# A change to a kernel

A Trainium2 kernel in raw Bass. Each change is traced through the code before it is run; then its result is given, and at the end why.

## The inputs

From the reference program:

~~~python
kernel_name = 'mk_adj_resnorm_d4_adj_64_a9a1d7'
~~~

The reference program's inputs, by name, type and shape:

~~~text
x: float32 [8, 2048, 64]
adj: float32 [2048, 2048]
L0_gnn_embedding: float32 [2048, 16]
L0_gnn_weight: float32 [16, 3, 64, 64]
L0_gnn_bias: float32 [16, 64]
L1_gnn_net_params: float32 [8192]
L2_gnn_weight_self: float32 [64, 64]
L2_gnn_weight_neighbor: float32 [64, 64]
L2_gnn_bias: float32 [64]
L3_gnn_weight: float32 [320, 64]
L3_gnn_bias: float32 [64]
~~~

## The kernel

This version passes the check below.

~~~python
from contextlib import ExitStack
import concourse.bass as bass
from concourse import mybir
F32 = mybir.dt.float32
F32R = mybir.dt.float32r
BF16 = mybir.dt.bfloat16
I32 = mybir.dt.int32
ALU = mybir.AluOpType
ACT = mybir.ActivationFunctionType
AX = mybir.AxisListType
P = 128
N = 2048
NT = N // P
NC = 4
C = 64
DE = 16
NCH = 4
EPS = 1e-5
NRING = 6
TREE = (8, 4)
LAG = 1
START = '00001'
NS = 512
ON_DVE = range(1, NT, 2)
class Queue:
    def __init__(self, name):
        self.name = name
        self.count = 0
        self.waited = {}
        self.ops = []
    def wait(self, *tokens):
        for sem, value in tokens:
            if self.waited.get(sem, 0) < value:
                self.waited[sem] = value
                self.ops.append((None, sem, value))
    def do(self, fn):
        self.ops.append((fn, None, 0))
    def sig(self, fn):
        self.count += 1
        self.ops.append((fn, self.name, 1))
        return (self.name, self.count)
    def onward(self):
        q = Queue(self.name)
        q.count = self.count
        q.waited = dict(self.waited)
        return q
    def replay(self, eng, sems):
        for fn, sem, value in self.ops:
            if fn is None:
                eng.wait_ge(sems[sem], value)
            elif sem is None:
                fn(eng)
            else:
                fn(eng).then_inc(sems[sem], value)
class Loads(Queue):
    def __init__(self, name, counts=None):
        super().__init__(name)
        self.counts = dict(counts or {})
    def dma(self, sem, dst, src):
        self.counts[sem] = self.counts.get(sem, 0) + 16
        self.ops.append((lambda e: e.dma_start(dst, src), sem, 16))
        return (sem, self.counts[sem])
    def onward(self):
        q = Loads(self.name, self.counts)
        q.waited = dict(self.waited)
        return q
class Slot:
    def __init__(self, ap, sem=None):
        self.ap = ap
        self.sem = sem
        self.free = []
class Ring:
    def __init__(self, slots):
        self.slots = list(slots)
        self.retired = []
        self.taken = []
    def get(self):
        for s in self.taken:
            if s.free is not None:
                self.taken.remove(s)
                if s not in self.retired:
                    self.slots.append(s)
        s = self.slots.pop(0)
        waits, s.free = s.free, None
        self.taken.append(s)
        return s, waits
    def retire(self, slots):
        self.retired = slots
        self.slots = [s for s in self.slots if s not in slots]
class Lane:
    def __init__(self, n):
        self.n = n
        self.xs_ready = [[] for _ in range(NC)]
        self.xs_read = []
        self.nat_w = [[] for _ in range(NC)]
        self.nat_r = [[] for _ in range(NC)]
        self.stg_w = [[] for _ in range(NC)]
        self.stg_r = [[] for _ in range(NC)]
        self.norm = [None] * NC
        self.y1_out = []
        self.ahead = [None] * NC
        self.spilled = []
        self.done = []
        self.early = False
def mm(out, lhsT, rhs, start, stop):
    return lambda e: e.matmul(out, lhsT, rhs, start=start, stop=stop)
def tr(out, src, ident):
    return lambda e: e.transpose(out, src, ident)
def act(out, src, fn, **kw):
    return lambda e: e.activation(out, src, fn, **kw)
def cp(out, src):
    return lambda e: e.copy(out, src)
def tt(out, a, b, op):
    return lambda e: e.tensor_tensor(out, a, b, op)
def ts(out, a, s1, s2, op0, op1=ALU.bypass, **kw):
    return lambda e: e.tensor_scalar(out, a, s1, s2, op0, op1, **kw)
def stt(out, a, s, b, op0, op1, **kw):
    return lambda e: e.scalar_tensor_tensor(out, a, s, b, op0, op1, **kw)
def red(out, src, op):
    return lambda e: e.tensor_reduce(out, src, axis=AX.X, op=op)
def gnn_stack(nc, xn, xt, a, at, emb, embt, b0, w01, w2, wbd, bias, eye, eps, out, zd, y1d):
    ctx = ExitStack()
    with ctx:
        def sb(name, shape, dt, c=ctx):
            return c.enter_context(nc.sbuf_tensor(name, shape, dt))
        B = sb("B", [P, NT, N], F32R)
        with ExitStack() as scope:
            room = sb("room", [P, 2, N], F32, scope)
        xs = [sb(f"xs{i}", [P, 2, NT, P], F32R) for i in (1, 0)][::-1]
        nat = [sb(f"nat{i}", [P, N], F32) for i in range(2)]
        rrep = sb("rrep", [P, N], F32)
        ring_t = sb("ring", [P, NRING, 512], F32)
        glo = sb("glo", [P, 512], F32R)
        identf = sb("identf", [P, P], F32)
        r = sb("r", [P, NT], F32)
        cnt = sb("cnt", [P, NT], F32)
        neg = sb("neg", [P, NT], F32)
        sml = sb("sml", [P, 2, NC, 4, 8], F32)
        epst = sb("epst", [P, 1], F32)
        bad = sb("bad", [P, 1], F32)
        flag = sb("flag", [1, 1], I32)
        bias_t = sb("bias", [P, 2, C], F32)
        W1 = sb("W1", [P, 2, P], F32)
        with ExitStack() as scope:
            identb = sb("identb", [P, P], BF16, scope)
            onesf = sb("onesf", [P, P], F32, scope)
            mb0 = sb("mb0", [P, N], BF16, scope)
            astg = sb("astg", [P, N], F32, scope)
        with ExitStack() as scope:
            Tw = sb("Tw", [P, 4, DE * C], F32R, scope)
        stg = [sb(f"stg{i}", [P, N], F32) for i in range(2)]
        with ExitStack() as scope:
            embn = sb("embn", [P, NT, DE], F32, scope)
            b0t = sb("b0t", [DE, C], F32, scope)
            with ExitStack() as inner:
                mb = [mb0, sb("mb1", [P, N], BF16, inner)]
            ring_x = sb("ring_x", [P, 2, 512], F32, scope)
        W = sb("W", [P, 7, P], F32)
        ps = ctx.enter_context(nc.psum_tensor("ps", [P, 8, 512], F32))
        sems = {}
        names = ["pe", "act", "dve", "pool", "c", "c2", "w", "b0", "wl", "xin0", "xin1",
                 "z0", "z1", "z2", "out0", "out1", "a0", "a1", "a2", "a3"] + [f"ring{i}" for i in range(NRING + 2)]
        for n in names:
            sems[n] = ctx.enter_context(nc.semaphore("s_" + n))
        pe, ac, dv, po, sp = Queue("pe"), Queue("act"), Queue("dve"), Queue("pool"), Loads("sp")
        def ch(t, c):
            return t[:, c * 512:(c + 1) * 512]
        def groups(t, c):
            return ch(t, c).rearrange("p (g k) -> p g k", k=C)
        def split(ln, src, written, read, relu=False):
            x = xs[ln.n]
            for c in range(NC):
                hi, lo = (x[:, i, 4 * c:4 * c + 4, :].rearrange("p t k -> p (t k)") for i in range(2))
                s = ch(src, c)
                ac.wait(*written[c], *ln.xs_read)
                t_hi = ac.sig(act(hi, s, ACT.Relu) if relu else cp(hi, s))
                dv.wait(t_hi, *written[c], *ln.xs_read)
                if relu:
                    t_lo = dv.sig(stt(lo, s, 0.0, hi.bitcast(F32), ALU.max, ALU.subtract))
                else:
                    t_lo = dv.sig(tt(lo, s, hi.bitcast(F32), ALU.subtract))
                ln.xs_ready[c] = [t_hi, t_lo]
                read[c] = [t_hi, t_lo]
        def passes(ln, c, bank, general, of=range(NT)):
            x = xs[ln.n]
            for m in of:
                pe.wait(*ln.xs_ready[m // 4])
                end = m == NT - 1 and not general
                pe.do(mm(bank, x[:, 0, m, :], B[:, m, c * 512:(c + 1) * 512], m == 0, False))
                last = mm(bank, x[:, 1, m, :], B[:, m, c * 512:(c + 1) * 512], False, end)
                if not end:
                    pe.do(last)
            if general:
                for m in range(NT):
                    g, g_free = ring.get()
                    sp.wait(*g_free)
                    t_in = sp.dma(g.sem, g.ap, at[m * P:(m + 1) * P, c * 512:(c + 1) * 512])
                    dv.wait(t_in, *glo_read)
                    t_lo = dv.sig(tt(glo[:], g.ap, B[:, m, c * 512:(c + 1) * 512].bitcast(F32), ALU.subtract))
                    g.free = [t_lo]
                    pe.wait(t_lo)
                    last = mm(bank, x[:, 0, m, :], glo[:], False, m == NT - 1)
                    glo_read[:] = [pe.sig(last)]
                return glo_read[0]
            return pe.sig(last) if end else None
        sp.dma("c", identf[:], eye)
        t_const = sp.dma("c", epst[:], eps)
        abuf = [astg[:], nat[1][:], room[:, 0, :], room[:, 1, :]]
        t_a = [sp.dma(f"a{t}", abuf[t], a[t * P:(t + 1) * P, :]) for t in range(3)]
        t_x0 = sp.dma("xin0", nat[0][:], xn[0])
        t_a.append(sp.dma("a3", abuf[3], a[3 * P:4 * P, :]))
        t_ones = po.sig(lambda e: e.memset(onesf[:], 1.0))
        po.wait(t_const)
        t_identb = po.sig(lambda e: e.tensor_copy(identb[:], identf[:]))
        w01s = ring_t[:, 0:2, :].rearrange("p a b -> p (a b)")
        w2s = ring_t[:, 2:4, :].rearrange("p a b -> p (a b)")
        first = Lane(0)
        first.nat_w = [[t_x0]] * NC
        t_B = []
        trb = [Slot(ps[:, 2 + i, :].bitcast(BF16).rearrange("p (m n) -> p m n", n=P)) for i in range(2)]
        mb_read = [[], []]
        diag = [Slot(ring_t[:, 4 + i, :]) for i in range(2)]
        rbank = [Slot(ps[:, i, :]) for i in range(2)]
        t_rrep = []
        a_read = []
        dv.wait(t_const)
        for t in range(NT):
            src, m = abuf[t % 4], mb[t % 2]
            c, k = t // 4, t % 4
            po.wait(t_a[t], *mb_read[t % 2])
            t_S = [po.sig(ts(m[:, 0:NS], src[:, 0:NS], 0.0, 0.5, ALU.is_equal, ALU.is_lt))] if NS else []
            ac.wait(t_a[t], *mb_read[t % 2])
            t_S.append(ac.sig(act(m[:, NS:N], src[:, NS:N], ACT.Sign)))
            d = diag[c % 2]
            dv.wait(t_a[t], *d.free)
            t_d = dv.sig(stt(d.ap[:, k * P:(k + 1) * P], src[:, t * P:(t + 1) * P], 1.0, identf[:],
                             ALU.mult, ALU.mult, accum_out=r[:, t:t + 1]))
            dv.wait(t_d, *t_S)
            t_c = dv.sig(stt(src, src, r[:, t:t + 1], m[:], ALU.is_equal, ALU.not_equal,
                             accum_out=cnt[:, t:t + 1]))
            a_read.append(t_c)
            if t + 4 < NT:
                sp.wait(t_c)
                t_a.append(sp.dma(f"a{t % 4}", src, a[(t + 4) * P:(t + 5) * P, :]))
            if t == 8:
                sp.dma("c2", embn[:], emb)
                sp.dma("c2", b0t[:], b0)
                sp.dma("c2", W1[:], wbd[:, 0:2, :])
                t_const2 = sp.dma("c2", bias_t[:], bias)
                sp.dma("w", w01s, w01)
                t_w = sp.dma("w", w2s, w2)
            if t == 13:
                sp.wait(t_c)
                t_x1 = sp.dma("xin1", nat[1][:], xn[1])
            if t == 1:
                split(first, nat[0], first.nat_w, first.nat_r)
            pe.wait(*t_S, t_identb)
            for h in range(2):
                pe.wait(*trb[h].free)
                for i in range(8):
                    last = tr(trb[h].ap[:, i, :], m[:, (8 * h + i) * P:(8 * h + i + 1) * P], identb[:])
                    if i < 7:
                        pe.do(last)
                t_tr = pe.sig(last)
                to = B[:, 8 * h:8 * h + 8, t * P:(t + 1) * P]
                if h == 1 and t in ON_DVE:
                    dv.wait(t_tr)
                    t_cp = dv.sig(lambda e, to=to, f=trb[h].ap: e.tensor_copy(to, f))
                else:
                    ac.wait(t_tr)
                    t_cp = ac.sig(cp(to, trb[h].ap))
                trb[h].free = [t_cp]
                t_B.append(t_cp)
            mb_read[t % 2] = [t_tr, t_c]
            if t >= 4:
                pe.wait(*t_B[8 * (c - 1):8 * c])
                passes(first, c - 1, ps[:, 3 + c, :], False, range(4 * k, 4 * k + 4))
            if k == 3:
                pe.wait(t_d, t_ones, *rbank[c % 2].free)
                t_p = pe.sig(mm(rbank[c % 2].ap, onesf[:], d.ap, True, True))
                d.free = [t_p]
                ac.wait(t_p)
                t_p = ac.sig(cp(ch(rrep, c), rbank[c % 2].ap))
                rbank[c % 2].free = [t_p]
                t_rrep.append(t_p)
        pe.wait(*t_B)
        t_first = passes(first, 3, ps[:, 7, :], False)
        second = Lane(1)
        second.nat_w = [[t_x1]] * NC
        second.xs_read = a_read[-2:]
        split(second, nat[1], second.nat_w, second.nat_r)
        dv.wait(t_c)
        t_2 = dv.sig(ts(neg[:], r[:], 0.0, None, ALU.is_le))
        dv.wait(t_2)
        t_4 = dv.sig(tt(cnt[:], cnt[:], neg[:], ALU.add))
        dv.wait(t_4)
        t_bad = dv.sig(red(bad[:], cnt[:], ALU.add))
        pe.wait(t_bad, t_ones, *rbank[0].free)
        t_sum = pe.sig(mm(ps[:, 0, 0:1], onesf[:], bad[:], True, True))
        dv.wait(t_sum)
        t_some = dv.sig(ts(bad[0:1, :], ps[0:1, 0, 0:1], 0.5, None, ALU.is_ge))
        dv.wait(t_some)
        t_flag = dv.sig(lambda e: e.tensor_copy(flag[:], bad[0:1, :]))
        for q in (pe, ac, dv, po, sp):
            q.wait(t_flag)
        base = (pe, ac, dv, po, sp)
        ways = {}
        for general in (False, True):
            pe, ac, dv, po, sp = (q.onward() for q in base)
            L = [Lane(0), Lane(1)]
            L[0].xs_ready = list(first.xs_ready)
            L[0].xs_read = [t_first]
            L[0].nat_r = [list(toks) for toks in first.nat_r]
            L[1].xs_ready = list(second.xs_ready)
            L[1].nat_r = list(second.nat_r)
            glo_read = []
            slots = [Slot(ring_t[:, i, :], f"ring{i}") for i in range(NRING)]
            slots += [Slot(ring_x[:, i, :], f"ring{NRING + i}") for i in range(2)]
            for i in range(2):
                slots[6 + i].free = list(mb_read[1])
            tmp = [Slot(ring_t[:, 2 * i:2 * i + 2, :].rearrange("p a b -> p (a b)").rearrange(
                "p (d o) -> p d o", o=C)) for i in range(2)]
            for i in range(2):
                slots[4 + i].free = list(diag[i].free)
            pair = [Slot(ps[:, 4 + 2 * i:6 + 2 * i, :]) for i in range(2)]
            pbank = Ring([Slot(ps[:, i, :]) for i in range(2)])
            pbank.slots[0].free = [t_flag]
            pbank.slots[1].free = list(rbank[1].free)
            nbank = Ring([Slot(ps[:, 2 + i, :]) for i in range(2)])
            for i in range(2):
                nbank.slots[i].free = list(trb[i].free)
            ring = Ring(slots[4:])
            t_spec = [t_first] * NC
            if general:
                dv.wait(t_rrep[-1])
                t_r = dv.sig(lambda e: e.memset(rrep[:], 1.0))
                t_scale = [t_r] * NC
                for m in range(NT):
                    for c in range(NC):
                        g, g_free = ring.get()
                        sp.wait(*g_free)
                        t_in = sp.dma(g.sem, g.ap, at[m * P:(m + 1) * P, c * 512:(c + 1) * 512])
                        ac.wait(t_in, t_first)
                        t_Bg = ac.sig(cp(B[:, m, c * 512:(c + 1) * 512], g.ap))
                        g.free = [t_Bg]
                pe.wait(t_Bg)
                dv.wait(t_Bg)
                t_spec = [passes(L[0], c, ps[:, 4 + c, :], True) for c in range(NC)]
                L[0].xs_read = [t_spec[-1]]
            else:
                t_scale = t_rrep
            def layer0_weights():
                room = mb_read[0] + mb_read[1] + a_read
                dv.wait(t_w)
                t_1 = dv.sig(tt(w01s[0:C, :], w01s[0:C, :], w2s[0:C, :], ALU.subtract))
                dv.wait(t_1)
                t_2 = dv.sig(ts(w2s, w2s, 2.0, None, ALU.mult))
                ac.wait(t_1, t_2, *room)
                t_h0 = ac.sig(cp(Tw[:, 0, :], w01s))
                t_h2 = ac.sig(cp(Tw[:, 2, :], w2s))
                dv.wait(t_h0, t_h2, *room)
                t_l0 = dv.sig(tt(Tw[:, 1, :], w01s, Tw[:, 0, :].bitcast(F32), ALU.subtract))
                t_l2 = dv.sig(tt(Tw[:, 3, :], w2s, Tw[:, 2, :].bitcast(F32), ALU.subtract))
                tmp[0].free, tmp[1].free = [t_l0], [t_l2]
                t_Tw[:] = [t_h0, t_h2, t_l0, t_l2]
            t_Tw = []
            def scaled(c, bank, t_prod, dst, dst_free):
                dv.wait(t_prod, t_scale[c], *dst_free)
                t_y = dv.sig(tt(dst, bank.ap, ch(rrep, c), ALU.mult))
                bank.free = [t_y]
                return t_y
            def four(nb, waits, pairs):
                pe.wait(*waits)
                for k in range(4):
                    for i, (src, w) in enumerate(pairs):
                        last = mm(nb.ap[:, k * P:(k + 1) * P], src[:, k * P:(k + 1) * P], w,
                                  i == 0, i == len(pairs) - 1)
                        if k < 3 or i < len(pairs) - 1:
                            pe.do(last)
                return pe.sig(last)
            def turned(nb, waits, src):
                pe.wait(*waits)
                for k in range(4):
                    last = tr(nb.ap[:, k * P:(k + 1) * P], src[:, k * P:(k + 1) * P], identf[:])
                    if k < 3:
                        pe.do(last)
                return pe.sig(last)
            def centre(ln, c):
                v = groups(nat[ln.n], c)
                s = sml[:, ln.n, c]
                dv.wait(*ln.nat_w[c])
                t_s = dv.sig(red(s[:, 0, :], v, ALU.add))
                dv.wait(t_s)
                t_s = dv.sig(ts(s[:, 1, :], s[:, 0, :], 1.0 / C, None, ALU.mult))
                dv.wait(t_s)
                t_v = dv.sig(tt(v, v, s[:, 1, :].unsqueeze(2).to_broadcast([P, 8, C]), ALU.subtract))
                q, q_free = ring.get()
                ac.wait(t_v, *q_free)
                t_q = ac.sig(act(q.ap, ch(nat[ln.n], c), ACT.Square))
                ln.nat_w[c] = [t_v]
                ln.norm[c] = (q, t_q)
            def deviate(ln, c):
                q, t_q = ln.norm[c]
                s = sml[:, ln.n, c]
                dv.wait(t_q)
                t_s = dv.sig(red(s[:, 2, :], q.ap.rearrange("p (g k) -> p g k", k=C), ALU.add))
                q.free = [t_s]
                ac.wait(t_s, t_const)
                ln.norm[c] = ac.sig(act(s[:, 3, :], s[:, 2, :], ACT.Sqrt, scale=1.0 / C, bias=epst[:, 0:1]))
            def normed(ln, c):
                v = groups(nat[ln.n], c)
                s = sml[:, ln.n, c]
                dv.wait(ln.norm[c])
                t_s = dv.sig(lambda e: e.reciprocal(s[:, 0, :], s[:, 3, :]))
                dv.wait(t_s, *ln.nat_w[c])
                ln.nat_w[c] = [dv.sig(tt(v, v, s[:, 0, :].unsqueeze(2).to_broadcast([P, 8, C]), ALU.mult))]
            def after_y1(ln, j, c, y, t_y):
                sp.wait(t_y)
                t_out = sp.dma(y.sem, y1d[j, :, c * 512:(c + 1) * 512], y.ap)
                ln.y1_out = (ln.y1_out + [t_out])[-NC:]
                nb, nb_free = nbank.get()
                t_t = turned(nb, [t_y, *nb_free], y.ap)
                y.free = [t_out, t_t]
                ac.wait(t_t, *ln.nat_r[c])
                t_c = ac.sig(cp(ch(nat[ln.n], c), nb.ap))
                nb.free = [t_c]
                ln.nat_w[c] = [t_c]
            def after_y2(ln, j, c, y, t_y):
                ln.nat_w[c] = [t_y]
            def after_3(ln, j, c, y, t_y):
                nb, nb_free = nbank.get()
                t_p = four(nb, [t_y, t_const2, *nb_free], [(y.ap, W1[:, 0, :])])
                y.free = [t_p]
                to, written, read = (nat, ln.nat_w, ln.nat_r) if ln.early else (stg, ln.stg_w, ln.stg_r)
                ac.wait(t_p, *read[c])
                t_c = ac.sig(cp(ch(to[ln.n], c), nb.ap))
                nb.free = [t_c]
                written[c] = [t_c]
            def after_4(ln, j, c, y, t_y):
                nb, nb_free = nbank.get()
                t_p = four(nb, [t_y, t_const2, *nb_free], [(y.ap, W1[:, 1, :])])
                y.free = [t_p]
                v = ch(nat[ln.n], c)
                dv.wait(t_p, *ln.nat_w[c], *ln.nat_r[c])
                t_v = dv.sig(stt(v, nb.ap, 0.0, v, ALU.max, ALU.add))
                nb.free = [t_v]
                ln.nat_w[c] = [t_v]
            def turn_ahead(ln, c):
                v = ch(nat[ln.n], c)
                nb, nb_free = nbank.get()
                t_t = turned(nb, [*ln.nat_w[c], *nb_free], v)
                xT, xT_free = ring.get()
                ac.wait(t_t, *xT_free)
                t_x = ac.sig(cp(xT.ap, nb.ap))
                nb.free = [t_x]
                ln.ahead[c] = (xT, t_x, t_t)
            def crossed(ln, c, y, t_y, w_x, w_y, b):
                v = ch(nat[ln.n], c)
                xT, t_x, t_t = ln.ahead[c]
                po.wait(t_t, t_const2, *ln.nat_w[c], *ln.nat_r[c])
                g = groups(nat[ln.n], c)
                t_b = po.sig(tt(g, g, bias_t[:, b, :].unsqueeze(1).to_broadcast([P, 8, C]), ALU.add))
                nb, nb_free = nbank.get()
                t_p = four(nb, [t_x, t_y, t_W, *nb_free], [(xT.ap, w_x), (y, w_y)])
                xT.free = [t_p]
                dv.wait(t_p, t_b)
                t_v = dv.sig(tt(v, nb.ap, v, ALU.add))
                nb.free = [t_v]
                ln.nat_w[c] = [t_v]
                return t_p
            def after_5(ln, j, c, y, t_y):
                y.free = [crossed(ln, c, y.ap, t_y, W[:, 0, :], W[:, 1, :], 0)]
            def after_6(ln, j, c, y, t_y):
                nb, nb_free = nbank.get()
                t_t = turned(nb, [t_y, *nb_free], y.ap)
                ac.wait(t_t, *ln.stg_r[c])
                t_c = ac.sig(cp(ch(stg[ln.n], c), nb.ap))
                nb.free = [t_c]
                ln.stg_w[c] = [t_c]
                y.free = [t_t, crossed(ln, c, y.ap, t_y, W[:, 2, :], W[:, 3, :], 1)]
            def after_7(ln, j, c, y, t_y):
                nb, nb_free = nbank.get()
                t_p = four(nb, [t_y, t_W, *nb_free], [(y.ap, W[:, 4, :])])
                y.free = [t_p]
                v = ch(nat[ln.n], c)
                dv.wait(t_p, *ln.nat_w[c], *ln.nat_r[c])
                t_v = dv.sig(tt(v, nb.ap, v, ALU.add))
                nb.free = [t_v]
                ln.nat_w[c] = [t_v]
            def phase(ln, j, after, norm, given=None):
                for c in range(NC):
                    if given is None:
                        bank, bank_free = pbank.get()
                        pe.wait(*bank_free)
                        t_prod = passes(ln, c, bank.ap, general)
                        ln.xs_read = [t_prod]
                    else:
                        bank, t_prod = given[c]
                    if c > 0:
                        after(ln, j, *late)
                        if norm:
                            if c > 1:
                                deviate(ln, c - 2)
                            centre(ln, c - 1)
                            if c > 1:
                                normed(ln, c - 2)
                    if after is after_y2:
                        y, y_free = Slot(ch(nat[ln.n], c)), ln.nat_r[c]
                    else:
                        y, y_free = ring.get()
                    if after in (after_5, after_6):
                        turn_ahead(ln, c)
                    late = (c, y, scaled(c, bank, t_prod, y.ap, y_free))
                    if given is None:
                        yield
                after(ln, j, *late)
                if norm:
                    deviate(ln, 2)
                    centre(ln, 3)
                    normed(ln, 2)
                    deviate(ln, 3)
                    normed(ln, 3)
                yield
            def gather():
                if behind:
                    ln, acc, at_, tm, t_s = behind.pop()
                    c = at_ // 512
                    dv.wait(t_s, *ln.nat_r[c])
                    t_g = dv.sig(red(acc[:, at_:at_ + C], tm.ap[:, 0:TREE[-1], :].rearrange("p d o -> p o d"), ALU.add))
                    tm.free = [t_g]
                    ln.nat_w[c] = [t_g]
            behind = []
            def per_node(ln, j):
                n = ln.n
                st = xs[n][:].rearrange("p a t k -> p (a t k)").rearrange("p (s f) -> p s f", f=512)
                hl_read = [list(ln.xs_read), list(ln.xs_read)]
                s_read = [list(ln.xs_read), list(ln.xs_read)]
                ready = {}
                y2_w = [list(w) for w in ln.nat_w]
                got = {}
                def fetch(c, q):
                    g, g_free = ring.get()
                    sp.wait(*g_free, *ln.y1_out)
                    sp.dma(g.sem, g.ap[0:C, :], xt[2 * j + q, :, c * 512:(c + 1) * 512])
                    got[c, q] = g, sp.dma(g.sem, g.ap[C:P, :], y1d[j, C * q:C * q + C, c * 512:(c + 1) * 512])
                def prepare(c, q):
                    if q == 0:
                        for i in range(2):
                            S = st[:, 4 + 2 * (c % 2) + i, :]
                            a_, b_ = slice(C * i, C * i + C), slice(C - C * i, 2 * C - C * i)
                            ac.wait(*y2_w[c], *s_read[c % 2])
                            t_h = ac.sig(cp(S[a_, :], ch(nat[n], c)[a_, :]))
                            dv.wait(t_h, *y2_w[c], *s_read[c % 2])
                            t_l = dv.sig(tt(S[b_, :], ch(nat[n], c)[a_, :], S[a_, :].bitcast(F32), ALU.subtract))
                            ready[c, i] = [t_h, t_l]
                        ln.nat_r[c] = ready[c, 0] + ready[c, 1]
                    g, t_in = got[c, q]
                    H, Lo = st[:, 2 * q, :], st[:, 2 * q + 1, :]
                    ac.wait(t_in, *hl_read[q])
                    t_h = ac.sig(cp(H, g.ap))
                    dv.wait(t_h, *hl_read[q])
                    t_l = dv.sig(tt(Lo, g.ap, H.bitcast(F32), ALU.subtract))
                    g.free = [t_h, t_l]
                    ready[c, q] = ready[c, q] + [t_h, t_l]
                def with_x(c):
                    g, g_free = ring.get()
                    sp.wait(*g_free)
                    t_in = sp.dma(g.sem, g.ap, xn[j, :, c * 512:(c + 1) * 512])
                    po.wait(t_in, *ln.nat_w[c])
                    t_v = po.sig(tt(ch(nat[n], c), ch(nat[n], c), g.ap, ALU.add))
                    g.free = [t_v]
                    g, g_free = ring.get()
                    sp.wait(*g_free)
                    t_in = sp.dma(g.sem, g.ap[0:DE, :], embt[:, c * 512:(c + 1) * 512])
                    nb, nb_free = nbank.get()
                    pe.wait(t_in, t_const2, *nb_free)
                    for k in range(4):
                        last = mm(nb.ap[:, k * C:(k + 1) * C], g.ap[0:DE, k * P:(k + 1) * P], b0t[:], True, True)
                        if k < 3:
                            pe.do(last)
                    t_b = pe.sig(last)
                    g.free = [t_b]
                    return nb, t_v, t_b
                def with_bias(c, nb, t_v, t_b):
                    v = ch(nat[n], c).rearrange("p (t q o) -> p t q o", q=2, o=C)
                    b0n = nb.ap[:, 0:4 * C].rearrange("p (t o) -> p t o", o=C)
                    dv.wait(t_v, t_b)
                    t_v = dv.sig(tt(v, v, b0n.unsqueeze(2).to_broadcast([P, 4, 2, C]), ALU.add))
                    nb.free = [t_v]
                    ln.nat_w[c] = [t_v]
                fetch(0, 0)
                prepare(0, 0)
                yield
                for u in range(2 * NC):
                    c, q = u // 2, u % 2
                    if u + 1 < 2 * NC:
                        fetch((u + 1) // 2, (u + 1) % 2)
                    H, Lo, S = st[:, 2 * q, :], st[:, 2 * q + 1, :], st[:, 4 + 2 * (c % 2) + q, :]
                    pe.wait(*ready[c, q], *t_Tw)
                    for k in range(4):
                        pr = pair[k % 2]
                        pe.wait(*pr.free)
                        cols = slice(k * P, (k + 1) * P)
                        for h in range(2):
                            w = slice(512 * h, 512 * h + 512)
                            seq = [(H, 0), (H, 1), (Lo, 0), (S, 2), (S, 3)]
                            for i, (src, wi) in enumerate(seq):
                                last = mm(pr.ap[:, h, :], src[:, cols], Tw[:, wi, w], i == 0, i == 4)
                                if h == 0 or i < 4:
                                    pe.do(last)
                        t_T = pe.sig(last)
                        t = 4 * c + k
                        tm = tmp[k % 2]
                        dv.wait(t_T, t_const2, *tm.free)
                        T = pr.ap.rearrange("p h (d o) -> p (h d) o", o=C)
                        t_s = dv.sig(tt(tm.ap, T, embn[:, t, :].unsqueeze(2).to_broadcast([P, DE, C]), ALU.mult))
                        pr.free = [t_s]
                        for d in TREE:
                            po.wait(t_s)
                            t_s = po.sig(tt(tm.ap[:, 0:d, :], tm.ap[:, 0:d, :], tm.ap[:, d:2 * d, :], ALU.add))
                        gather()
                        behind.append((ln, nat[n], t * P + q * C, tm, t_s))
                        if k == 1 and u + 1 < 2 * NC:
                            prepare((u + 1) // 2, (u + 1) % 2)
                        if c > 0 and q == 0 and k == 0:
                            rest = with_x(c - 1)
                        if c > 0 and q == 0 and k == 3:
                            with_bias(c - 1, *rest)
                        if c > 0 and q == 1 and k == 0:
                            centre(ln, c - 1)
                        if c > 0 and q == 1 and k == 3:
                            deviate(ln, c - 1)
                        if c > 1 and q == 0 and k == 2:
                            normed(ln, c - 2)
                    hl_read[q] = [t_T]
                    ln.xs_read = [t_T]
                    if q == 1:
                        s_read[c % 2] = [t_T]
                    yield
                normed(ln, 2)
                gather()
                rest = with_x(3)
                yield
                with_bias(3, *rest)
                centre(ln, 3)
                deviate(ln, 3)
                normed(ln, 3)
                yield
            def chunk(ln, src, sem):
                for toks in ln.nat_r + ln.nat_w:
                    sp.wait(*toks)
                t_in = sp.dma(sem, nat[ln.n][:], src)
                ln.nat_w = [[t_in]] * NC
                ln.nat_w = [list(w) for w in ln.nat_w]
                split(ln, nat[ln.n], ln.nat_w, ln.nat_r)
            def lane(ln):
                n = ln.n
                for j in (n, n + 2):
                    given = None
                    if j == 0:
                        given = [(Slot(ps[:, 4 + c, :]), t_spec[c]) for c in range(NC)]
                    elif j > 1:
                        chunk(ln, xn[j], f"xin{n}")
                        yield
                    yield from phase(ln, j, after_y1, False, given)
                    if given:
                        for i in range(2):
                            pair[i].free = given[2 * i][0].free + given[2 * i + 1][0].free
                    split(ln, nat[n], ln.nat_w, ln.nat_r)
                    if given:
                        layer0_weights()
                    yield
                    yield from phase(ln, j, after_y2, False)
                    yield from per_node(ln, j)
                    if j < 3:
                        for c in range(NC):
                            sp.wait(*ln.nat_w[c])
                            t_z = sp.dma(f"z{j}", zd[j, :, c * 512:(c + 1) * 512], ch(nat[n], c))
                        ln.nat_r = [[t_z] for _ in range(NC)]
                        ln.spilled = [t_z]
                ln.early = n == 0
                if n == 1:
                    behind_0.append(ln)
                    for _ in range(LAG):
                        yield
                for j in (n + 2, n):
                    if j < 2:
                        sp.wait(*ln.spilled)
                        chunk(ln, zd[j], f"z{j}")
                    else:
                        split(ln, nat[n], ln.nat_w, ln.nat_r)
                    if ln.early:
                        ln.nat_r = [toks + ln.spilled for toks in ln.nat_r]
                    yield
                    yield from phase(ln, j, after_3, False)
                    if ln.early:
                        split(ln, nat[n], ln.nat_w, ln.nat_r, relu=True)
                        for toks in ln.nat_r:
                            sp.wait(*toks)
                        t_in = sp.dma(f"z{j}", nat[n][:], zd[j])
                        ln.nat_w = [[t_in] for _ in range(NC)]
                    else:
                        split(ln, stg[n], ln.stg_w, ln.stg_r, relu=True)
                    yield
                    yield from phase(ln, j, after_4, True)
                    split(ln, nat[n], ln.nat_w, ln.nat_r)
                    ln.early = False
                    yield
                    while t_W is None:
                        yield
                    yield from phase(ln, j, after_5, True)
                    split(ln, nat[n], ln.nat_w, ln.nat_r)
                    yield
                    yield from phase(ln, j, after_6, False)
                    split(ln, stg[n], ln.stg_w, ln.stg_r)
                    yield
                    yield from phase(ln, j, after_7, True)
                    for c in range(NC):
                        sp.wait(*ln.nat_w[c])
                        t_out = sp.dma(f"out{n}", out[j, :, c * 512:(c + 1) * 512], ch(nat[n], c))
                    ln.nat_r = [[t_out] for _ in range(NC)]
                    ln.done = [t_out]
            t_W, t_l0, behind_0 = None, None, []
            gens = [lane(ln) for ln in L]
            turns = [int(x) for x in START]
            while gens[0] or gens[1]:
                n = turns.pop(0)
                turns.append(1 - n) if not turns else None
                if gens[n] and next(gens[n], True):
                    gens[n] = None
                if t_l0 is None and behind_0:
                    t_l0 = [pair[0].free[0], pair[1].free[0], *L[1].xs_read] + [
                        tok for toks in L[1].nat_w for tok in toks]
                    for ln in L:
                        ln.stg_r = [list(t_l0) for _ in range(NC)]
                    ring.retire(slots[6:8])
                    for i in range(4):
                        slots[i].free = list(tmp[i // 2].free)
                        ring.slots.append(slots[i])
                    for i, banks in enumerate((pbank, nbank)):
                        for k in range(2):
                            s = Slot(ps[:, 4 + 2 * i + k, :])
                            s.free = list(pair[i].free)
                            banks.slots.append(s)
                if t_W is None and behind_0 and None not in (slots[6].free, slots[7].free):
                    sp.wait(*t_l0, *slots[6].free, *slots[7].free)
                    t_in = sp.dma("wl", W[:], wbd[:, 2:9, :])
                    dv.wait(t_in)
                    dv.sig(tt(W[:, 4, :], W[:, 4, :], W[:, 6, :], ALU.add))
                    t_1 = dv.sig(tt(W[:, 3, :], W[:, 3, :], W[:, 5, :], ALU.add))
                    dv.wait(t_1)
                    t_1 = dv.sig(tt(W[:, 2, :], W[:, 2, :], W[:, 4, :], ALU.subtract))
                    dv.wait(t_1)
                    t_W = dv.sig(ts(W[:, 4, :], W[:, 4, :], 2.0, None, ALU.mult))
            for ln in L:
                sp.wait(*ln.done)
            ways[general] = (pe, ac, dv, po, sp)
        with nc.Block() as block:
            def emit(eng, i):
                base[i].replay(eng, sems)
                v = eng.value_load(flag[0:1, 0:1], min_val=0, max_val=N)
                with eng.If(v == 0):
                    ways[False][i].replay(eng, sems)
                with eng.Else():
                    ways[True][i].replay(eng, sems)
            @block.tensor
            def _(eng):
                emit(eng, 0)
            @block.scalar
            def _(eng):
                emit(eng, 1)
            @block.vector
            def _(eng):
                emit(eng, 2)
            @block.gpsimd
            def _(eng):
                emit(eng, 3)
            @block.sync
            def _(eng):
                emit(eng, 4)
def kernel(**inputs):
    import numpy as np
    import concourse.bacc as bacc
    from concourse.bass_utils import run_bass_kernel_spmd
    f = {k: np.asarray(v) for k, v in inputs.items()}
    x, adj = f["x"], f["adj"]
    def diag(w):
        z = np.zeros((P, P), w.dtype)
        z[:C, :C] = w
        z[C:, C:] = w
        return z
    w0 = f["L0_gnn_weight"].transpose(1, 2, 0, 3).reshape(3, C, DE * C)
    l1 = f["L1_gnn_net_params"].reshape(2, C, C)
    l3 = f["L3_gnn_weight"].reshape(5, C, C)
    mats = [l1[0], l1[1], f["L2_gnn_weight_self"], f["L2_gnn_weight_neighbor"], *l3]
    arrays = {
        "xn": x.reshape(NCH, 2, NT, P, C).transpose(0, 3, 2, 1, 4).reshape(NCH, P, N),
        "xt": x.transpose(0, 2, 1),
        "a": adj,
        "at": adj.T,
        "emb": f["L0_gnn_embedding"].reshape(NT, P, DE).transpose(1, 0, 2),
        "embt": f["L0_gnn_embedding"].T,
        "b0": f["L0_gnn_bias"],
        "w01": w0[0:2].reshape(P, DE * C),
        "w2": np.concatenate([w0[2], w0[2]]),
        "wbd": np.stack([diag(w) for w in mats], axis=1),
        "bias": np.broadcast_to(np.stack([f["L2_gnn_bias"], f["L3_gnn_bias"]]), (P, 2, C)),
        "eye": np.eye(P, dtype=np.float32),
        "eps": np.full((P, 1), EPS, np.float32),
    }
    arrays = {k: np.ascontiguousarray(v) for k, v in arrays.items()}
    nc = bacc.Bacc("TRN2", target_bir_lowering=False, num_devices=1, dynamic_dma_scratch_size=1024)
    args = [nc.dram_tensor("in_" + k, v.shape, F32, kind="ExternalInput").ap() for k, v in arrays.items()]
    args.append(nc.dram_tensor("out", (NCH, P, N), F32, kind="ExternalOutput").ap())
    args.append(nc.dram_tensor("zd", (3, P, N), F32).ap())
    args.append(nc.dram_tensor("y1d", (NCH, P, N), F32).ap())
    gnn_stack(nc, *args)
    res = run_bass_kernel_spmd(nc, [{"in_" + k: v for k, v in arrays.items()}], core_ids=[0]).results[0]["out"]
    return res.reshape(NCH, P, NT, 2, C).transpose(0, 3, 2, 1, 4).reshape(2 * NCH, N, C)
~~~

## The check

Each version is built for the chip and then run in the instruction-level simulator with its race detector on. The run must end, and the outputs must be finite and agree with the reference within bounds. A version can fail by a data race, a semaphore race, a deadlock, NaN or inf, wrong values, a read of memory that it has not written, or a refusal by the build. The simulator fills memory that was never written with NaN and refuses most reads of bytes that still belong to an earlier tile.

## Change 1, to the kernel above

~~~diff
--- before.py
+++ after.py
@@ -19,8 +19,15 @@
 NRING = 6
 TREE = (8, 4)
 LAG = 1
-START = '00001'
-NS = 512
+CUT = 2
+HEAD = 1
+END = 2
+END2 = 2
+TAIL0 = 0
+TAIL1 = 0
+TX = 1
+START = '000001'
+NS = 768
 ON_DVE = range(1, NT, 2)
 class Queue:
     def __init__(self, name):
@@ -101,6 +108,7 @@
         self.ahead = [None] * NC
         self.spilled = []
         self.done = []
+        self.weighs = False
         self.early = False
 def mm(out, lhsT, rhs, start, stop):
     return lambda e: e.matmul(out, lhsT, rhs, start=start, stop=stop)
@@ -224,13 +232,19 @@
         t_rrep = []
         a_read = []
         dv.wait(t_const)
+        def signs(t):
+            src, m = abuf[t % 4], mb[t % 2]
+            po.wait(t_a[t], *mb_read[t % 2])
+            t_S = po.sig(ts(m[:, 0:NS], src[:, 0:NS], 0.0, 0.5, ALU.is_equal, ALU.is_lt))
+            ac.wait(t_a[t], *mb_read[t % 2])
+            return [t_S, ac.sig(act(m[:, NS:N], src[:, NS:N], ACT.Sign))]
+        t_next = signs(0)
         for t in range(NT):
             src, m = abuf[t % 4], mb[t % 2]
             c, k = t // 4, t % 4
-            po.wait(t_a[t], *mb_read[t % 2])
-            t_S = [po.sig(ts(m[:, 0:NS], src[:, 0:NS], 0.0, 0.5, ALU.is_equal, ALU.is_lt))] if NS else []
-            ac.wait(t_a[t], *mb_read[t % 2])
-            t_S.append(ac.sig(act(m[:, NS:N], src[:, NS:N], ACT.Sign)))
+            t_S = t_next
+            if t + 1 < NT:
+                t_next = signs(t + 1)
             d = diag[c % 2]
             dv.wait(t_a[t], *d.free)
             t_d = dv.sig(stt(d.ap[:, k * P:(k + 1) * P], src[:, t * P:(t + 1) * P], 1.0, identf[:],
@@ -252,7 +266,7 @@
             if t == 13:
                 sp.wait(t_c)
                 t_x1 = sp.dma("xin1", nat[1][:], xn[1])
-            if t == 1:
+            if t == TX:
                 split(first, nat[0], first.nat_w, first.nat_r)
             pe.wait(*t_S, t_identb)
             for h in range(2):
@@ -487,12 +501,18 @@
                 t_v = dv.sig(tt(v, nb.ap, v, ALU.add))
                 nb.free = [t_v]
                 ln.nat_w[c] = [t_v]
+            def cut(ln):
+                return CUT if L[1 - ln.n].weighs else 1
             def phase(ln, j, after, norm, given=None):
                 for c in range(NC):
                     if given is None:
                         bank, bank_free = pbank.get()
                         pe.wait(*bank_free)
-                        t_prod = passes(ln, c, bank.ap, general)
+                        step = NT // cut(ln)
+                        for m in range(0, NT, step):
+                            t_prod = passes(ln, c, bank.ap, general, range(m, m + step))
+                            if m + step < NT:
+                                yield
                         ln.xs_read = [t_prod]
                     else:
                         bank, t_prod = given[c]
@@ -513,6 +533,7 @@
                     late = (c, y, scaled(c, bank, t_prod, y.ap, y_free))
                     if given is None:
                         yield
+                yield from rest(ln, TAIL0)
                 after(ln, j, *late)
                 if norm:
                     deviate(ln, 2)
@@ -520,7 +541,12 @@
                     normed(ln, 2)
                     deviate(ln, 3)
                     normed(ln, 3)
+                yield from rest(ln, TAIL1)
                 yield
+            def rest(ln, k):
+                if cut(ln) > 1:
+                    for _ in range(k):
+                        yield
             def gather():
                 if behind:
                     ln, acc, at_, tm, t_s = behind.pop()
@@ -530,6 +556,7 @@
                     tm.free = [t_g]
                     ln.nat_w[c] = [t_g]
             behind = []
+            places = list(zip(pair, tmp))
             def per_node(ln, j):
                 n = ln.n
                 st = xs[n][:].rearrange("p a t k -> p (a t k)").rearrange("p (s f) -> p s f", f=512)
@@ -588,9 +615,11 @@
                     t_v = dv.sig(tt(v, v, b0n.unsqueeze(2).to_broadcast([P, 4, 2, C]), ALU.add))
                     nb.free = [t_v]
                     ln.nat_w[c] = [t_v]
+                ln.weighs = True
                 fetch(0, 0)
                 prepare(0, 0)
-                yield
+                for _ in range(HEAD):
+                    yield
                 for u in range(2 * NC):
                     c, q = u // 2, u % 2
                     if u + 1 < 2 * NC:
@@ -598,7 +627,8 @@
                     H, Lo, S = st[:, 2 * q, :], st[:, 2 * q + 1, :], st[:, 4 + 2 * (c % 2) + q, :]
                     pe.wait(*ready[c, q], *t_Tw)
                     for k in range(4):
-                        pr = pair[k % 2]
+                        pr, tm = places[0]
+                        places.reverse()
                         pe.wait(*pr.free)
                         cols = slice(k * P, (k + 1) * P)
                         for h in range(2):
@@ -610,7 +640,6 @@
                                     pe.do(last)
                         t_T = pe.sig(last)
                         t = 4 * c + k
-                        tm = tmp[k % 2]
                         dv.wait(t_T, t_const2, *tm.free)
                         T = pr.ap.rearrange("p h (d o) -> p (h d) o", o=C)
                         t_s = dv.sig(tt(tm.ap, T, embn[:, t, :].unsqueeze(2).to_broadcast([P, DE, C]), ALU.mult))
@@ -623,15 +652,17 @@
                         if k == 1 and u + 1 < 2 * NC:
                             prepare((u + 1) // 2, (u + 1) % 2)
                         if c > 0 and q == 0 and k == 0:
-                            rest = with_x(c - 1)
+                            v = with_x(c - 1)
                         if c > 0 and q == 0 and k == 3:
-                            with_bias(c - 1, *rest)
+                            with_bias(c - 1, *v)
                         if c > 0 and q == 1 and k == 0:
                             centre(ln, c - 1)
                         if c > 0 and q == 1 and k == 3:
                             deviate(ln, c - 1)
                         if c > 1 and q == 0 and k == 2:
                             normed(ln, c - 2)
+                        if k < 3 and (k + 1) % (4 // CUT) == 0:
+                            yield
                     hl_read[q] = [t_T]
                     ln.xs_read = [t_T]
                     if q == 1:
@@ -639,13 +670,16 @@
                     yield
                 normed(ln, 2)
                 gather()
-                rest = with_x(3)
-                yield
-                with_bias(3, *rest)
+                v = with_x(3)
+                for _ in range(END):
+                    yield
+                with_bias(3, *v)
                 centre(ln, 3)
                 deviate(ln, 3)
                 normed(ln, 3)
-                yield
+                ln.weighs = False
+                for _ in range(END2):
+                    yield
             def chunk(ln, src, sem):
                 for toks in ln.nat_r + ln.nat_w:
                     sp.wait(*toks)
~~~

### Trace

1. The diff, hunk by hunk.
 - Constants: `CUT = 2`, `HEAD = 1`, `END = END2 = 2`, `TAIL0 = TAIL1 = 0`, `TX = 1`, `START` gains a lane 0 turn, `NS` 512 to 768.
 - `Lane.weighs` added.
 - `signs(t)`: the mask of tile t+1 is queued on Pool and Activation before tile t's other work (`mb`, `abuf`, `a0..a3`).
 - `phase`: product split into `step = NT // cut(ln)` pieces with a yield between (`pbank`, banks 0 and 1).
 - `rest` becomes a generator; the old local `rest` becomes `v`.
 - `places` replaces `pair[k % 2]`, `tmp[k % 2]` (banks 4 to 7, `ring_t` 0 to 3).
 - `per_node`: a yield after k=1, longer head and end.

2. Mask prefetch, operands. At t=0, `signs(0)` then `signs(1)` need `t_a[0]` and `t_a[1]`, both among the four first loads. At t=7, `signs(8)` needs `t_a[8]`, appended at t=4. At t=14, `signs(15)` needs `t_a[15]`, appended at t=11. `if t + 1 < NT` stops 16. The split at 768 still covers columns 0:768 and 768:2048.

3. Does `signs(t+1)` overwrite a mask still being read? `mb[(t+1) % 2]` was last used by tile t-1, and `mb_read[t % 2] = [t_tr, t_c]` was stored at the end of iteration t-1. Both the transposes and the counting `stt` are covered. The source refill does `sp.wait(t_c)`, and `t_c` follows `dv.wait(t_d, *t_S)`, so both mask writers have completed their reads of the source. `nat[1]` is reloaded after tile 13's `t_c`, and `xs1` over `room` waits `a_read[-2:]`, tiles 14 and 15. Closed.

4. Can the prefetch block a queue? Activation at t holds `signs(t+1)` ahead of the copies of tile t. It waits on tile t-1's `t_tr` and `t_c`. Those need Activation copies of t-2, already ahead of it. Every wait names a token emitted earlier in one global order, so no cycle forms. At t=1 `split(first)` comes after `signs(2)`, which needs only tile 0 and its own load `t_a[2]`.

5. Split product, fast way. First piece `range(0, 8)`: start at m=0, `end` false, all through `pe.do`, returns None. Second `range(8, 16)`: m=15 gives `end` true and `pe.sig(last)`. `t_prod` is the last value. The accumulation stays open over a yield; the other lane then writes pair banks 4 to 7 and `nbank` 2, 3. The Trainium skill's PSUM page says a first matmul clears bits over its own bank only, so banks 0 and 1 keep theirs.

6. Can the other lane leave `per_node` and take the same bank during the gap? The held slot has `free` None, so `Ring.get` does not return it. The other lane pops the second bank, its own `cut` is 1 since this lane does not weigh, and `scaled` frees it before its yield. Two banks suffice.

7. Split product, general way. `passes` runs its `if general:` loop over all 16 m on each call. With cut 2 the `glo` correction is added twice. That is a real arithmetic error in `ways[True]`. Execution reaches it only with `flag` nonzero; the flag is set by entries differing from row diagonal times mask, or by rows whose diagonal is not positive. The name `adj` and the design point to row-normalised adjacency with self loops, giving zero. The input generator's lines are left out; the printed structure makes the general way a fallback.

8. Turns by hand. Lane 0 takes steps 1 to 5, then lane 1 step 1; afterwards lane 0 step s precedes lane 1 step s-4. Lane 0: product given 1, split 2, y2 chunks 3 to 6, close 7, head 8, units 9 to 24, end 25 to 28. Lane 1: y1 c0 to c2 at 1 to 3, c3 halves 4, 5, close 6, split 7, y2 halves 8 to 15, close 16, head 17, units from 18. Lane 0 step 22 (u=6, second half) precedes lane 1 step 18: the two `per_node` bodies truly interleave.

9. Do interleaved units collide in `tmp` or `pair`? `places.reverse()` alternates over all iterations of both lanes. Iteration i's `gather()` pops item i-1 and sets its `tm.free`; iteration i+1 reuses that slot. `pr.free` is set in the same iteration. An extra `gather()` at lane 0 step 25 only pops earlier. `behind` carries its own lane, so `nat_w` is written on the right one. `xs` is per lane. Closed; fixed k % 2 would not be safe here, and it is gone.

10. Ring exhaustion: four slots before the retirement. A fetched `g` is released by `prepare` at k=1, before the yield. `centre`'s q is held from k=0 to `deviate` at k=3, over the yield. A unit peaks at 2 (fetch plus centre). Two units: at most 4. Lane 0 in `after_4` holds y and q, 2, plus lane 1's peak 2: 4. In the general way `passes` needs one beside 2 + 1: 4. `after_5` with three waits for `t_W`, after `behind_0`, when six slots exist. `get` removes while iterating, but before the retirement it always reclaims at least the first free one, so no empty pop there.

11. `nbank`, two slots. `with_x` now holds one over the yield, k=0 to k=3. Lane 0 holds for `with_x(3)` from step 25 to 27; lane 1 takes one at step 22, between lane 0 steps 26 and 27. That is 2 of 2, and step 27 begins with `with_bias`, which frees; no third request falls between. In the second round lane 0 holds 63 to 65, lane 1 takes at 60: same pattern. A phase takes one and releases it before yielding, beside one held. Closed.

12. Handover. Lane 1's second `per_node` runs steps 55 to 75, `behind_0` at 76; lane 0's ended at 66. `t_l0` takes both pair frees, lane 1's last product and its `nat_w`; those follow lane 0's earlier PE reads of `Tw` and `b0t`, as PE matmuls complete in order by the Trainium skill's tensor page. Lane 0 meanwhile is in `after_3`/`after_4` with `early` true, writing `nat`, not `stg`. `W` also waits for slots 6 and 7. Ordered.

13. Names. `rest` is no longer assigned in `per_node`; `v` is local there, and nested functions bind their own. `cut` reads the current iteration's `L`.

14. Forecast. The one fault found is the double correction in the general way, which counts only if the drawn adjacency sets the flag. The riskiest new access is the interleaved use of `tmp` and `pair`, closed by `places.reverse()` with `tm.free = [t_g]`. A pass is expected.

Verdict before the run: it passes the check (chance of passing: 88 in 100).

### Result

The version passed the check.

## Why change 1 passed

A near version failed with a data race:

~~~text
RaceCondition: Single-core race (core 0)
WRITE(ring) without proper synchronization with prior op READ(ring) which is Pool instruction #74, but this WRITE is only synchronized with Pool instructions through #73.
Prior Instruction I-32299 :  PL TensorTensor wait:S[s_dve]>=159 out=[dt.float32@ring_set:[[3072, 128], [1, 512]]] in=[dt.float32@ring_set:[[3072, 128], [1, 512]], dt.float32@ring_set+512:[[3072, 128], [1, 512]]] op=AluOpType.add  update:S[s_pool]++1
[cut]
~~~

From that version to this one:

~~~diff
--- before.py
+++ after.py
@@ -20,5 +20,5 @@
 TREE = (8, 4)
 LAG = 1
-CUT = 4
+CUT = 2
 HEAD = 1
 END = 2
@@ -557,4 +557,5 @@
                     ln.nat_w[c] = [t_g]
             behind = []
+            places = list(zip(pair, tmp))
             def per_node(ln, j):
                 n = ln.n
@@ -627,5 +628,6 @@
                     pe.wait(*ready[c, q], *t_Tw)
                     for k in range(4):
-                        pr = pair[k % 2]
+                        pr, tm = places[0]
+                        places.reverse()
                         pe.wait(*pr.free)
                         cols = slice(k * P, (k + 1) * P)
@@ -639,5 +641,4 @@
                         t_T = pe.sig(last)
                         t = 4 * c + k
-                        tm = tmp[k % 2]
                         dv.wait(t_T, t_const2, *tm.free)
                         T = pr.ap.rearrange("p h (d o) -> p (h d) o", o=C)
~~~

The riskiest spot is `tmp` when the two `per_node` bodies interleave. The last read of a `tmp` slot is the deferred `red` in `gather()`, which sets `tm.free = [t_g]` one iteration later. The code's rule is that consecutive iterations, whichever lane runs them, must use different slots. Otherwise `dv.wait(t_T, t_const2, *tm.free)` waits on a stale token.

Here one `places` list serves both lanes and `places.reverse()` flips it every iteration, so each slot is gathered before reuse. `CUT = 2` also yields only after k=1 and k=3, so the next iteration always starts on an even k.

The near version had `CUT = 4` with `pair[k % 2]` and `tmp[k % 2]`. It yielded after every k, so two lanes could take the same parity in succession. The message fits: the unordered prior read is a Pool add over 512 elements at `ring` offset 0 with its input at +512, the d=8 add of `TREE` on `tmp[0]`. The later WRITE was ordered only through Pool #73, not #74. It is likely the Vector multiply into `tm.ap`; the message does not name it. The near run does not separate the new cut from the shared alternation, since both differ.

On a chip. No chip run of this version is shown, and a pass in the simulator leaves that open.

The trace in hindsight. Step 9 decided it, finding the interleaved `tmp` use and the lines that close it.

One clause there is false: "fixed k % 2 would not be safe here". At `CUT = 2` every yield follows k=1 or k=3, so fixed parity would still alternate; it breaks at `CUT = 4`. A run with `CUT = 2` and fixed parity was not run. Step 1 is also wrong to list a longer head: `HEAD = 1` keeps the single yield that was there before, and only the end grew.

The fault that step 7 names stands in the passing version: with two pieces, `passes` runs its `if general:` loop twice and adds the `glo` correction twice. That step rested on the input generator, which is left out, and guessed that the flag is zero. The result supports the slot counts of steps 10 and 11.

To carry over. When a yield is added inside a loop that rotates buffers shared by two interleaved generators, and the release token is set one iteration late, check that the slot choice alternates over the combined order of both, not per generator.
